# Per-sample conditional channel mixing, then adapter-selected projection, both added residually

A Trainium2 kernel in raw Bass, and a series of changes to it. Each change is traced through the code, then its result is given.

The kernel sorts the 128 samples by adapter id into steps of at most two samples and writes a table of sample, group and chunk numbers that every engine but GpSimd reads. In each step the tensor engine mixes channels through a block-diagonal `w0`, the vector engine adds `x_in` to form `x1`, and `x1` is transposed and split into hi and lo parts. Adapter weights arrive in chunks of 128 rows through two `w_nat` buffers, are transposed into `wt_ps`, and are kept as `w_hi` and `w_lo` in a buffer chosen by group parity. `sum_y` accumulates three products per block into `y_ps`, `make_y` adds `x1`, and the scalar engine stores `y`. Counting semaphores order all of this; some start above zero, so that the first wait on a free buffer is met at once.

## The reference

~~~python
import numpy as np
import jax
import jax.numpy as jnp
def _softmax(x, axis=-1):
    return jax.nn.softmax(x, axis=axis)
def _gelu(x):
    return jax.nn.gelu(x, approximate=True)
def _silu(x):
    return jax.nn.silu(x)
def _sigmoid(x):
    return jax.nn.sigmoid(x)
def _layernorm(x, axis=-1, eps=1e-05):
    m = jnp.mean(x, axis=axis, keepdims=True)
    v = jnp.var(x, axis=axis, keepdims=True)
    return (x - m) / jnp.sqrt(v + eps)
def _scatter_add(tgt, idx, src, axis=0):
    return tgt.at[idx].add(src)
def _segment_sum(src, seg, n):
    return jax.ops.segment_sum(src, seg, n)
kernel_name = 'mk_cond_resid_d2_seqx_r4_3e3668'
def setup_inputs(seed: int=0):
    np.random.seed(seed)
    _w = jnp.asarray
    def _rec_inputs():
        import jax
        import jax.numpy as jnp
        _rk = jax.random.key(seed)
        x = -7.109e-05 + 0.9999 * jax.random.normal(jax.random.fold_in(_rk, 1), (128, 64, 1024), jnp.float32)
        _lenS = 64 - jax.random.randint(jax.random.fold_in(_rk, 7), (128,), 0, max(1, 64 // 4) + 1, jnp.int32)
        _lenS2 = 64 - jax.random.randint(jax.random.fold_in(_rk, 8), (128,), 0, max(1, 64 // 4) + 1, jnp.int32)
        itok_B_0_15 = jax.random.randint(jax.random.fold_in(_rk, 11), (128,), 0, 16, jnp.int32)
        itok_B_3_7 = jax.random.randint(jax.random.fold_in(_rk, 12), (128,), 3, 8, jnp.int32)
        return (x, itok_B_0_15, itok_B_3_7)
    x, itok_B_0_15, itok_B_3_7 = _rec_inputs()
    def _L0_cond_setup():
        import jax, jax.numpy as jnp
        import numpy as np
        NUM_CONDITIONS = 16
        IN_CH = 64
        OUT_CH = 64
        B = 64
        T = 1024
        key = jax.random.key(seed)
        k_x, k_w, k_c = jax.random.split(key, 3)
        x = jax.random.normal(k_x, (B, IN_CH, T), dtype=jnp.float32)
        bound = float(np.sqrt(6.0 / IN_CH))
        weights = jax.random.uniform(k_w, (NUM_CONDITIONS, IN_CH, OUT_CH), dtype=jnp.float32, minval=-bound, maxval=bound)
        condition = jax.random.randint(k_c, (B,), 0, NUM_CONDITIONS, dtype=jnp.int64)
        return {'x': x, 'weights': weights, 'condition': condition}
    _L0_cond_all = _L0_cond_setup()
    _L0_cond_in = {k: v for k, v in _L0_cond_all.items() if k in ('weights',)}
    del _L0_cond_all
    def _L1_cond_setup():
        import jax, jax.numpy as jnp
        import numpy as np
        MAX_LORAS, OUT, IN = (8, 1024, 1024)
        B, S = (4, 512)
        key = jax.random.key(seed)
        k1, k2, k3 = jax.random.split(key, 3)
        x = jax.random.normal(k1, (B, S, IN), dtype=jnp.float32)
        weight = jax.random.normal(k2, (MAX_LORAS, OUT, IN), dtype=jnp.float32) * 0.02
        adapter_ids = jax.random.randint(k3, (B,), 0, MAX_LORAS, dtype=jnp.int32)
        return {'x': x, 'weight': weight, 'adapter_ids': adapter_ids}
    _L1_cond_all = _L1_cond_setup()
    _L1_cond_in = {k: v for k, v in _L1_cond_all.items() if k in ('weight',)}
    del _L1_cond_all
    return {'x': x, 'itok_B_0_15': itok_B_0_15, 'itok_B_3_7': itok_B_3_7, 'L0_cond_weights': _L0_cond_in['weights'], 'L1_cond_weight': _L1_cond_in['weight']}
def reference(x, itok_B_0_15, itok_B_3_7, L0_cond_weights, L1_cond_weight):
    import jax
    import jax.numpy as jnp
    def _L0_cond_ref(x, weights, condition):
        import jax, jax.numpy as jnp
        import numpy as np
        NUM_CONDITIONS = 16
        IN_CH = 64
        OUT_CH = 64
        B = 64
        T = 1024
        W = weights[condition]
        return jnp.einsum('bct,bcd->bdt', x, W)
    def _L1_cond_ref(x, weight, adapter_ids):
        import jax, jax.numpy as jnp
        import numpy as np
        MAX_LORAS, OUT, IN = (8, 1024, 1024)
        B, S = (4, 512)
        w = weight[adapter_ids]
        return jnp.einsum('bsi,boi->bso', x, w)
    x = x + _L0_cond_ref(x, L0_cond_weights, itok_B_0_15)
    x = x + _L1_cond_ref(x, L1_cond_weight, itok_B_3_7)
    return x
_drawn_inputs = setup_inputs
def setup_inputs(seed=0):
    import zlib
    import numpy as np
    out = dict(_drawn_inputs(seed))
    spreads = {}
    factors = {}
    for name, (base, spread) in spreads.items():
        noise = np.random.default_rng([zlib.crc32(name.encode()), seed]).standard_normal(out[name].shape)
        drawn = base * np.exp(spread * noise) if base else spread * noise
        out[name] = jnp.asarray(drawn.astype(out[name].dtype))
    for name, factor in factors.items():
        out[name] = (out[name] * factor).astype(out[name].dtype)
    return out
~~~

## The kernel

This version passes the check below.

~~~python
from contextlib import ExitStack
import concourse.bass as bass
from concourse import mybir
P = 128
ALU = mybir.AluOpType
ACT = mybir.ActivationFunctionType
AX_X = mybir.AxisListType.X
F32 = mybir.dt.float32
F32R = mybir.dt.float32r
I32 = mybir.dt.int32
FIELDS = 8
SAMPLE_A, SAMPLE_B, COND_A, COND_B, GROUP, CHUNKS_BEFORE, CHUNKS, STORES = range(FIELDS)
def conditional_residual_kernel(nc, x, cond_ids, adapter_ids, cond_w, adapter_w, out):
    B, C, T = x.shape
    NCOND = cond_w.shape[0]
    NAD, O, _ = adapter_w.shape
    KT = T // P
    CHUNKS_PER_GROUP = O // P
    HALF = 512
    NH = T // HALF
    TPB = HALF // P
    assert B == P and 2 * C == P and T == O == 2 * HALF
    x_rows = x.rearrange("b c t -> (b c) t")
    out_rows = out.rearrange("b c t -> (b c) t")
    cond_rows = cond_w.rearrange("n c d -> (n c) d")
    adapter_rows = adapter_w.rearrange("n o i -> (n o) i")
    with ExitStack() as ctx:
        def sb(name, shape, dt=F32):
            return ctx.enter_context(nc.sbuf_tensor(name, shape, dt))
        def bank(name):
            return ctx.enter_context(nc.psum_tensor(name, [P, HALF], F32))
        def sem(name):
            return ctx.enter_context(nc.semaphore(name))
        w_hi = sb("w_hi", [P, 2, KT, O], F32R)
        w_lo = sb("w_lo", [P, 2, KT, O], F32R)
        w_nat = [sb(f"w_nat{q}", [P, T]) for q in range(2)]
        x_in = [sb(f"x_in{h}", [P, T]) for h in range(2)]
        w0 = [sb(f"w0_{h}", [P, P]) for h in range(2)]
        x1 = [sb(f"x1_{h}", [P, T]) for h in range(2)]
        x1t_hi = [sb(f"x1t_hi{h}", [P, KT, P], F32R) for h in range(2)]
        x1t_lo = [sb(f"x1t_lo{h}", [P, KT, P], F32R) for h in range(2)]
        y = [sb(f"y{h}", [P, T]) for h in range(2)]
        ids_i = sb("ids_i", [P, 2], I32)
        ids = sb("ids", [P, 2])
        wrap = sb("wrap", [P, 2])
        wrapped = sb("wrapped", [P, 2])
        col_i = sb("col_i", [P, P], I32)
        row_i = sb("row_i", [P, 1], I32)
        col = sb("col", [P, P])
        col2 = sb("col2", [P, P])
        row = sb("row", [P, 1])
        before = sb("before", [P, P])
        ones = sb("ones", [P, P])
        ident = sb("ident", [P, P])
        member = sb("member", [P, NAD])
        looked = sb("looked", [P, 3, NAD])
        picked = sb("picked", [P, 3, NAD])
        own = sb("own", [P, 3])
        pairs_i = sb("pairs_i", [P, NAD], I32)
        cnt = sb("cnt", [P, 2, NAD])
        sums = [sb(f"sums{k}", [P, 2, NAD]) for k in range(3)]
        pos = sb("pos", [P, 1])
        vals = sb("vals", [P, 5])
        hot = [sb(f"hot{k}", [P, P]) for k in range(2)]
        got = sb("got", [P, 2, 5])
        absent = sb("absent", [P, 1])
        fill = sb("fill", [P, 2])
        rank = sb("rank", [P, 4])
        table = sb("table", [P, FIELDS])
        table_i = sb("table_i", [P, FIELDS], I32)
        slot_row = sb("slot_row", [1, P + 1, FIELDS], I32)
        is_group = sb("is_group", [1, NAD, NAD])
        used_id = sb("used_id", [1, NAD])
        group_id = sb("group_id", [1, NAD])
        group_row = sb("group_row", [1, NAD], I32)
        steps_f = sb("steps_f", [1, 1])
        steps_i = sb("steps_i", [1, 2], I32)
        y_ps = [bank(f"y_ps{n}") for n in range(NH)]
        x1_ps = [bank(f"x1_ps{n}") for n in range(NH)]
        x1t_ps = [bank(f"x1t_ps{n}") for n in range(NH)]
        wt_ps = [bank(f"wt_ps{n}") for n in range(NH)]
        ids_loaded = sem("ids_loaded")
        consts_made = sem("consts_made")
        dve_step = sem("dve_step")
        counted = sem("counted")
        hot_made = sem("hot_made")
        gathered = sem("gathered")
        table_made = sem("table_made")
        table_moved = sem("table_moved")
        groups_ready = sem("groups_ready")
        table_ready = sem("table_ready")
        x_loaded = [sem(f"x_loaded{h}") for h in range(2)]
        chunk_loaded = [sem(f"chunk_loaded{q}") for q in range(2)]
        chunk_turned = sem("chunk_turned")
        chunk_hi_made = sem("chunk_hi_made")
        chunk_lo_made = sem("chunk_lo_made")
        x1_summed = sem("x1_summed")
        x1_made = sem("x1_made")
        x1_turned = sem("x1_turned")
        x1t_hi_made = sem("x1t_hi_made")
        x1t_lo_made = sem("x1t_lo_made")
        y_summed = sem("y_summed")
        y_made = sem("y_made")
        all_done = sem("all_done")
        y_stored = [sem(f"y_stored{h}") for h in range(2)]
        TURNED_AHEAD, LO_AHEAD, Y_AHEAD, STORED_AHEAD = 3, 2, 1, 16
        PER_X = 4 * 16
        def look(eng, s, *fields):
            top = {SAMPLE_A: B - 1, SAMPLE_B: B - 1, COND_A: NCOND - 1, COND_B: NCOND - 1,
                   GROUP: NAD - 1, CHUNKS_BEFORE: NAD * CHUNKS_PER_GROUP,
                   CHUNKS: NAD * CHUNKS_PER_GROUP, STORES: 2}
            return [eng.value_load(slot_row[0:1, bass.ds(s + 1, 1), f:f + 1].rearrange("p a b -> p (a b)"),
                                   min_val=0, max_val=top[f]) for f in fields]
        def look_steps(eng):
            return eng.value_load(steps_i[0:1, 1:2], min_val=B // 4, max_val=(B // 2 + NAD // 2 + 1) // 2)
        block = ctx.enter_context(nc.Block())
        @block.gpsimd
        def _(pool):
            nc.gpsimd.iota(col_i[:], [[1, P]], base=0, channel_multiplier=0).then_inc(consts_made, 1)
            nc.gpsimd.iota(row_i[:], [[0, 1]], base=0, channel_multiplier=1).then_inc(consts_made, 1)
            nc.gpsimd.memset(ones[:], 1.0).then_inc(consts_made, 1)
            pool.wait_ge(consts_made, 3)
            nc.gpsimd.affine_select(out=before[:], in_=ones[:], compare_op=ALU.is_gt, fill=0.0, base=0,
                                    pattern=[[1, P]], channel_multiplier=-1).then_inc(consts_made, 1)
            nc.gpsimd.affine_select(out=ident[:], in_=ones[:], compare_op=ALU.is_equal, fill=0.0, base=0,
                                    pattern=[[1, P]], channel_multiplier=-1).then_inc(consts_made, 1)
            for h in range(2):
                nc.gpsimd.memset(w0[h][:], 0.0).then_inc(consts_made, 1)
            nc.gpsimd.memset(slot_row[:, 0, :], 0).then_inc(consts_made, 1)
        CONSTS = 8
        @block.sync
        def _(sp):
            with nc.allow_non_contiguous_dma(reason="one index per partition"):
                sp.dma_start(ids_i[:, 0:1], adapter_ids.rearrange("(b u) -> b u", u=1)).then_inc(ids_loaded, 16)
                sp.dma_start(ids_i[:, 1:2], cond_ids.rearrange("(b u) -> b u", u=1)).then_inc(ids_loaded, 16)
            sp.wait_ge(table_made, 1)
            sp.dma_start(slot_row[:, 1:P + 1, :], table_i[:]).then_inc(table_moved, 16)
            sp.wait_ge(table_ready, 1)
            sp.wait_ge(consts_made, CONSTS)
            def load_x(s, h):
                a, b, ca, cb = look(sp, s, SAMPLE_A, SAMPLE_B, COND_A, COND_B)
                sp.dma_start(x_in[h][0:C, :], x_rows[bass.ds(a * C, C), :]).then_inc(x_loaded[h], 16)
                sp.dma_start(x_in[h][C:P, :], x_rows[bass.ds(b * C, C), :]).then_inc(x_loaded[h], 16)
                sp.dma_start(w0[h][0:C, 0:C], cond_rows[bass.ds(ca * C, C), :]).then_inc(x_loaded[h], 16)
                sp.dma_start(w0[h][C:P, C:P], cond_rows[bass.ds(cb * C, C), :]).then_inc(x_loaded[h], 16)
            def load_chunks(s):
                first, last = look(sp, s, CHUNKS_BEFORE, CHUNKS)
                with sp.If(last > first):
                    with sp.Fori(first, last) as k:
                        group = k // CHUNKS_PER_GROUP
                        ad = sp.value_load(group_row[0:1, bass.ds(group, 1)], min_val=0, max_val=NAD - 1)
                        src = adapter_rows[bass.ds((ad * CHUNKS_PER_GROUP + k % CHUNKS_PER_GROUP) * P, P), :]
                        with sp.If(k % 2 < 1):
                            sp.wait_ge(chunk_turned, 2 * k - 2 + TURNED_AHEAD)
                            sp.dma_start(w_nat[0][:], src).then_inc(chunk_loaded[0], 16)
                        with sp.Else():
                            sp.wait_ge(chunk_turned, 2 * k - 2 + TURNED_AHEAD)
                            sp.dma_start(w_nat[1][:], src).then_inc(chunk_loaded[1], 16)
            steps = look_steps(sp)
            for h in range(2):
                load_x(h, h)
            load_chunks(0)
            with sp.Fori(0, steps) as j:
                for h in range(2):
                    sp.wait_ge(x1_made, 4 * j + 2 * h + 2)
                    load_x(2 * j + h + 2, h)
                    load_chunks(2 * j + h + 1)
            for h in range(2):
                sp.wait_ge(x_loaded[h], PER_X * steps + PER_X)
            sp.sem_inc(all_done, 1)
        @block.tensor
        def _(pe):
            pe.sem_inc(chunk_turned, TURNED_AHEAD)
            pe.wait_ge(consts_made, CONSTS)
            pe.wait_ge(dve_step, 5)
            nc.tensor.matmul(x1_ps[0][:, 0:NAD], before[:], member[:], start=True, stop=True)
            nc.tensor.matmul(x1_ps[1][:, 0:NAD], ones[:], member[:], start=True, stop=True).then_inc(counted, 1)
            pe.wait_ge(hot_made, 1)
            nc.tensor.matmul(x1t_ps[0][:, 0:5], hot[0][:], vals[:], start=True, stop=True)
            nc.tensor.matmul(x1t_ps[1][:, 0:5], hot[1][:], vals[:], start=True, stop=True).then_inc(gathered, 1)
            pe.wait_ge(table_ready, 1)
            def sum_x1(s, h, n_uses):
                pe.wait_ge(x_loaded[h], PER_X * n_uses)
                for n in range(NH):
                    if s is not None:
                        pe.wait_ge(x1_made, 2 * s - 1 + n)
                    nc.tensor.matmul(x1_ps[n][:], w0[h][:], x_in[h][:, n * HALF:(n + 1) * HALF],
                                     start=True, stop=True).then_inc(x1_summed, 1)
            def turn_x1(s, h):
                for n in range(NH):
                    pe.wait_ge(x1_made, (2 * s if s is not None else 0) + n + 1)
                    if s is not None:
                        pe.wait_ge(x1t_lo_made, 2 * s - 1 + n)
                    for t in range(TPB):
                        c = n * TPB + t
                        mm = nc.tensor.transpose(x1t_ps[n][:, t * P:(t + 1) * P], x1[h][:, c * P:(c + 1) * P],
                                                 ident[:])
                    mm.then_inc(x1_turned, 1)
            def turn_chunk(k, q):
                pe.wait_ge(chunk_loaded[q], 16 * (k // 2) + 16)
                for n in range(NH):
                    pe.wait_ge(chunk_lo_made, 2 * k - 1 + n + LO_AHEAD)
                    for t in range(TPB):
                        c = n * TPB + t
                        mm = nc.tensor.transpose(wt_ps[n][:, t * P:(t + 1) * P], w_nat[q][:, c * P:(c + 1) * P],
                                                 ident[:])
                    mm.then_inc(chunk_turned, 1)
            def turn_chunks(first, last):
                with pe.If(last > first):
                    with pe.Fori(first, last) as k:
                        with pe.If(k % 2 < 1):
                            turn_chunk(k, 0)
                        with pe.Else():
                            turn_chunk(k, 1)
            def sum_y(h, n, buf):
                for t in range(KT):
                    whi = w_hi[:, bass.ds(buf, 1), t, n * HALF:(n + 1) * HALF].rearrange("p a o -> p (a o)")
                    wlo = w_lo[:, bass.ds(buf, 1), t, n * HALF:(n + 1) * HALF].rearrange("p a o -> p (a o)")
                    nc.tensor.matmul(y_ps[n][:], x1t_hi[h][:, t, :], whi, start=(t == 0), stop=False)
                    nc.tensor.matmul(y_ps[n][:], x1t_hi[h][:, t, :], wlo, start=False, stop=False)
                    mm = nc.tensor.matmul(y_ps[n][:], x1t_lo[h][:, t, :], whi, start=False, stop=(t == KT - 1))
                mm.then_inc(y_summed, 1)
            steps = look_steps(pe)
            sum_x1(None, 0, 1)
            turn_x1(None, 0)
            with pe.Fori(0, steps) as j:
                for h in range(2):
                    s = 2 * j + h
                    group, first, last = look(pe, s, GROUP, CHUNKS_BEFORE, CHUNKS)
                    buf = pe.snap(group % 2, min_val=0, max_val=1)
                    turn_chunks(first, last)
                    sum_x1(s + 1, 1 - h, j + 1 + h)
                    pe.wait_ge(x1t_lo_made, 4 * j + 2 * h + 2)
                    pe.wait_ge(chunk_lo_made, 2 * CHUNKS_PER_GROUP * group + 2 * CHUNKS_PER_GROUP + LO_AHEAD)
                    pe.wait_ge(y_made, 4 * j + 2 * h + Y_AHEAD)
                    sum_y(h, 0, buf)
                    turn_x1(s + 1, 1 - h)
                    sum_y(h, 1, buf)
        @block.scalar
        def _(act):
            for h in range(2):
                act.sem_inc(y_stored[h], STORED_AHEAD)
            act.wait_ge(table_ready, 1)
            def keep_x1t_hi(s, h):
                for n in range(NH):
                    act.wait_ge(x1_turned, (2 * s if s is not None else 0) + n + 1)
                    nc.scalar.activation(x1t_hi[h][:, n * TPB:(n + 1) * TPB, :],
                                         x1t_ps[n][:].rearrange("p (t m) -> p t m", t=TPB),
                                         ACT.Copy).then_inc(x1t_hi_made, 1)
            def keep_chunks_hi(first, last):
                with act.If(last > first):
                    with act.Fori(first, last) as k:
                        buf = (k // CHUNKS_PER_GROUP) % 2
                        at = bass.ds((k % CHUNKS_PER_GROUP) * P, P)
                        for n in range(NH):
                            act.wait_ge(chunk_turned, 2 * k + n + 1 + TURNED_AHEAD)
                            nc.scalar.activation(
                                w_hi[:, bass.ds(buf, 1), n * TPB:(n + 1) * TPB, at].rearrange("p a t m -> p (a t) m"),
                                wt_ps[n][:].rearrange("p (t m) -> p t m", t=TPB), ACT.Copy).then_inc(chunk_hi_made, 1)
            steps = look_steps(act)
            keep_x1t_hi(None, 0)
            with act.Fori(0, steps) as j:
                for h in range(2):
                    s = 2 * j + h
                    a, b, first, last, stores = look(act, s, SAMPLE_A, SAMPLE_B, CHUNKS_BEFORE, CHUNKS, STORES)
                    keep_chunks_hi(first, last)
                    keep_x1t_hi(s + 1, 1 - h)
                    with act.If(stores > 0):
                        act.wait_ge(y_made, 4 * j + 2 * h + 2 + Y_AHEAD)
                        act.dma_start(out_rows[bass.ds(a * C, C), :], y[h][0:C, :]).then_inc(y_stored[h], 16)
                    with act.Else():
                        act.sem_inc(y_stored[h], 16)
                    with act.If(stores > 1):
                        act.wait_ge(y_made, 4 * j + 2 * h + 2 + Y_AHEAD)
                        act.dma_start(out_rows[bass.ds(b * C, C), :], y[h][C:P, :]).then_inc(y_stored[h], 16)
                    with act.Else():
                        act.sem_inc(y_stored[h], 16)
            for h in range(2):
                act.wait_ge(y_stored[h], 32 * steps + STORED_AHEAD)
            act.sem_inc(all_done, 1)
        @block.vector
        def _(dve):
            chain = [0]
            def link(ins):
                chain[0] += 1
                ins.then_inc(dve_step, 1)
                dve.wait_ge(dve_step, chain[0])
            dve.sem_inc(chunk_lo_made, LO_AHEAD)
            dve.sem_inc(y_made, Y_AHEAD)
            dve.wait_ge(consts_made, CONSTS)
            dve.wait_ge(ids_loaded, 32)
            link(nc.vector.tensor_copy(ids[:], ids_i[:]))
            for f, n in ((0, NAD), (1, NCOND)):
                nc.vector.tensor_scalar(wrap[:, f:f + 1], ids[:, f:f + 1], 0.0, float(n), ALU.is_lt, ALU.mult)
            link(nc.vector.tensor_copy(row[:], row_i[:]))
            link(nc.vector.tensor_tensor(wrapped[:], ids[:], wrap[:], ALU.add))
            for f, n in ((0, NAD), (1, NCOND)):
                nc.vector.tensor_scalar(ids[:, f:f + 1], wrapped[:, f:f + 1], 0.0, float(n - 1), ALU.max, ALU.min)
            nc.vector.tensor_scalar(col2[:], col_i[:], 2.0, None, ALU.mult)
            link(nc.vector.tensor_copy(col[:], col_i[:]))
            link(nc.vector.tensor_scalar(member[:], col[:, 0:NAD], ids[:, 0:1], None, ALU.is_equal))
            dve.wait_ge(counted, 1)
            nc.vector.tensor_copy(looked[:, 0, :], x1_ps[0][:, 0:NAD])
            nc.vector.tensor_scalar(cnt[:, 1, :], x1_ps[1][:, 0:NAD], 1.0, None, ALU.min)
            link(nc.vector.tensor_scalar(pairs_i[:], x1_ps[1][:, 0:NAD], 1.0, None, ALU.add))
            link(nc.vector.tensor_scalar(pairs_i[:], pairs_i[:], 1, None, ALU.logical_shift_right))
            link(nc.vector.tensor_copy(cnt[:, 0, :], pairs_i[:]))
            src = cnt
            for k, step in enumerate((1, 2, 4)):
                nc.vector.tensor_copy(sums[k][:, :, 0:step], src[:, :, 0:step])
                link(nc.vector.tensor_tensor(sums[k][:, :, step:NAD], src[:, :, step:NAD], src[:, :, 0:NAD - step],
                                             ALU.add))
                src = sums[k]
            link(nc.vector.tensor_tensor(looked[:, 1:3, :], src[:], cnt[:], ALU.subtract))
            nc.vector.tensor_tensor(is_group[:], looked[0:1, 2:3, :].to_broadcast([1, NAD, NAD]),
                                    col[0:1, 0:NAD].rearrange("p (g u) -> p g u", u=1).to_broadcast([1, NAD, NAD]),
                                    ALU.is_equal)
            link(nc.vector.tensor_tensor(used_id[:], cnt[0:1, 1, :], col[0:1, 0:NAD], ALU.mult))
            link(nc.vector.tensor_tensor(is_group[:], is_group[:],
                                         used_id[:].rearrange("p (u a) -> p u a", u=1).to_broadcast([1, NAD, NAD]),
                                         ALU.mult))
            link(nc.vector.tensor_reduce(group_id[:], is_group[:], AX_X, ALU.add))
            nc.vector.tensor_copy(group_row[:], group_id[:])
            link(nc.vector.tensor_scalar(steps_i[:, 0:1], src[0:1, 0, NAD - 1:NAD], 1.0, None, ALU.add))
            link(nc.vector.tensor_scalar(steps_i[:, 1:2], steps_i[:, 0:1], 1, None, ALU.logical_shift_right))
            link(nc.vector.tensor_tensor(picked[:], looked[:],
                                         member[:].rearrange("p (u a) -> p u a", u=1).to_broadcast([P, 3, NAD]),
                                         ALU.mult))
            link(nc.vector.tensor_reduce(own[:], picked[:], AX_X, ALU.add))
            link(nc.vector.scalar_tensor_tensor(out=pos[:], in0=own[:, 1:2], scalar=2.0, in1=own[:, 0:1],
                                                op0=ALU.mult, op1=ALU.add))
            nc.vector.tensor_copy(vals[:, 0:1], row[:])
            nc.vector.tensor_copy(vals[:, 1:2], ids[:, 1:2])
            nc.vector.tensor_copy(vals[:, 2:4], own[:, 1:3])
            nc.vector.memset(vals[:, 4:5], 1.0)
            nc.vector.tensor_scalar(hot[0][:], col2[:], pos[:, 0:1], None, ALU.is_equal)
            nc.vector.tensor_scalar(hot[1][:], col2[:], 1.0, pos[:, 0:1], ALU.add, ALU.is_equal).then_inc(hot_made, 1)
            dve.wait_ge(gathered, 1)
            nc.vector.tensor_copy(got[:, 0, :], x1t_ps[0][:, 0:5])
            link(nc.vector.tensor_copy(got[:, 1, :], x1t_ps[1][:, 0:5]))
            link(nc.vector.tensor_scalar(absent[:], got[:, 1, 4:5], -1.0, 1.0, ALU.mult, ALU.add))
            link(nc.vector.tensor_scalar(fill[:], got[:, 0, 0:2], absent[:, 0:1], None, ALU.mult))
            nc.vector.tensor_tensor(table[:, SAMPLE_B:SAMPLE_B + 1], got[:, 1, 0:1], fill[:, 0:1], ALU.add)
            nc.vector.tensor_tensor(table[:, COND_B:COND_B + 1], got[:, 1, 1:2], fill[:, 1:2], ALU.add)
            nc.vector.tensor_copy(table[:, SAMPLE_A:SAMPLE_A + 1], got[:, 0, 0:1])
            nc.vector.tensor_copy(table[:, COND_A:COND_A + 1], got[:, 0, 1:2])
            nc.vector.tensor_copy(table[:, GROUP:GROUP + 1], got[:, 0, 3:4])
            nc.vector.memset(table[:, CHUNKS_BEFORE:CHUNKS_BEFORE + 1], 0.0)
            nc.vector.tensor_tensor(table[:, STORES:STORES + 1], got[:, 0, 4:5], got[:, 1, 4:5], ALU.add)
            link(nc.vector.tensor_tensor(rank[:, 0:1], row[:], got[:, 0, 2:3], ALU.subtract))
            nc.vector.tensor_scalar(rank[:, 1:2], rank[:, 0:1], float(CHUNKS_PER_GROUP), float(CHUNKS_PER_GROUP),
                                    ALU.min, ALU.add)
            link(nc.vector.tensor_scalar(rank[:, 3:4], src[:, 1, NAD - 1:NAD], float(CHUNKS_PER_GROUP), None, ALU.mult))
            link(nc.vector.scalar_tensor_tensor(out=rank[:, 2:3], in0=got[:, 0, 3:4], scalar=float(CHUNKS_PER_GROUP),
                                                in1=rank[:, 1:2], op0=ALU.mult, op1=ALU.add))
            link(nc.vector.tensor_tensor(rank[:, 0:1], rank[:, 2:3], rank[:, 3:4], ALU.min))
            link(nc.vector.tensor_tensor(table[:, CHUNKS:CHUNKS + 1], rank[:, 0:1], got[:, 0, 4:5], ALU.mult))
            nc.vector.tensor_copy(table_i[:], table[:]).then_inc(table_made, 1)
            dve.wait_ge(table_moved, 16)
            nc.vector.tensor_copy(slot_row[:, 1:P + 1, CHUNKS_BEFORE], slot_row[:, 0:P, CHUNKS]).then_inc(table_ready, 1)
            dve.wait_ge(table_ready, 1)
            def make_x1(s, h):
                for n in range(NH):
                    cols = slice(n * HALF, (n + 1) * HALF)
                    dve.wait_ge(x1_summed, (2 * s if s is not None else 0) + n + 1)
                    nc.vector.tensor_tensor(x1[h][:, cols], x1_ps[n][:], x_in[h][:, cols], ALU.add).then_inc(x1_made, 1)
            def keep_x1t_lo(s, h):
                for n in range(NH):
                    dve.wait_ge(x1t_hi_made, (2 * s if s is not None else 0) + n + 1)
                    nc.vector.tensor_tensor(x1t_lo[h][:, n * TPB:(n + 1) * TPB, :],
                                            x1t_ps[n][:].rearrange("p (t m) -> p t m", t=TPB),
                                            x1t_hi[h][:, n * TPB:(n + 1) * TPB, :].bitcast(F32),
                                            ALU.subtract).then_inc(x1t_lo_made, 1)
            def keep_chunks_lo(first, last):
                with dve.If(last > first):
                    with dve.Fori(first, last) as k:
                        buf = (k // CHUNKS_PER_GROUP) % 2
                        at = bass.ds((k % CHUNKS_PER_GROUP) * P, P)
                        for n in range(NH):
                            dve.wait_ge(chunk_hi_made, 2 * k + n + 1)
                            lo = w_lo[:, bass.ds(buf, 1), n * TPB:(n + 1) * TPB, at].rearrange("p a t m -> p (a t) m")
                            hi = w_hi[:, bass.ds(buf, 1), n * TPB:(n + 1) * TPB, at].rearrange("p a t m -> p (a t) m")
                            nc.vector.tensor_tensor(lo, wt_ps[n][:].rearrange("p (t m) -> p t m", t=TPB),
                                                    hi.bitcast(F32), ALU.subtract).then_inc(chunk_lo_made, 1)
            def make_y(j, h, n):
                cols = slice(n * HALF, (n + 1) * HALF)
                dve.wait_ge(y_summed, 4 * j + 2 * h + n + 1)
                nc.vector.tensor_tensor(y[h][:, cols], y_ps[n][:], x1[h][:, cols], ALU.add).then_inc(y_made, 1)
            steps = look_steps(dve)
            make_x1(None, 0)
            keep_x1t_lo(None, 0)
            with dve.Fori(0, steps) as j:
                for h in range(2):
                    s = 2 * j + h
                    first, last = look(dve, s, CHUNKS_BEFORE, CHUNKS)
                    keep_chunks_lo(first, last)
                    dve.wait_ge(y_made, 4 * j + 2 * h + Y_AHEAD)
                    make_x1(s + 1, 1 - h)
                    dve.wait_ge(y_stored[h], 32 * j + STORED_AHEAD)
                    make_y(j, h, 0)
                    keep_x1t_lo(s + 1, 1 - h)
                    make_y(j, h, 1)
_INS = ['x', 'itok_B_0_15', 'itok_B_3_7', 'L0_cond_weights', 'L1_cond_weight']
_OUTS = [((128, 64, 1024), 'float32')]
def kernel(**inputs):
    import numpy as _np
    import concourse.bacc as _bacc
    from concourse import mybir as _mybir
    from concourse.bass_utils import run_bass_kernel_spmd as _run
    nc = _bacc.Bacc("TRN2", target_bir_lowering=False, num_devices=1)
    arrays, args = {}, []
    for name in _INS:
        a = _np.ascontiguousarray(inputs[name])
        arrays[f"in_{name}_dram"] = a
        args.append(nc.dram_tensor(f"in_{name}_dram", a.shape, _mybir.dt.from_np(a.dtype), kind="ExternalInput").ap())
    for i, (shape, dtype) in enumerate(_OUTS):
        dt = _mybir.dt.from_np(_np.dtype(dtype))
        args.append(nc.dram_tensor(f"out_{i}_dram", shape, dt, kind="ExternalOutput").ap())
    conditional_residual_kernel(nc, *args)
    r = _run(nc, [arrays], core_ids=[0])
    got = tuple(r.results[0][f"out_{i}_dram"] for i in range(len(_OUTS)))
    return got[0]
~~~

## The check

Each version is built for the chip and then run in the instruction-level simulator with its race detector on. The run must end, and the outputs must be finite and agree with the reference within bounds. A version can fail by a data race (a PSUM bank conflict among them), a semaphore race, a deadlock, NaN or inf, wrong values, a read of memory that it has not written, or a refusal by the build. The simulator fills memory that was never written with NaN and refuses most reads of bytes that still belong to an earlier tile.

## Change 1, to the kernel above

~~~diff
--- before.py
+++ after.py
@@ -103,7 +103,6 @@
         y_made = sem("y_made")
         all_done = sem("all_done")
         y_stored = [sem(f"y_stored{h}") for h in range(2)]
-        TURNED_AHEAD, LO_AHEAD, Y_AHEAD, STORED_AHEAD = 3, 2, 1, 16
         PER_X = 4 * 16
         def look(eng, s, *fields):
             top = {SAMPLE_A: B - 1, SAMPLE_B: B - 1, COND_A: NCOND - 1, COND_B: NCOND - 1,
@@ -151,10 +150,10 @@
                         ad = sp.value_load(group_row[0:1, bass.ds(group, 1)], min_val=0, max_val=NAD - 1)
                         src = adapter_rows[bass.ds((ad * CHUNKS_PER_GROUP + k % CHUNKS_PER_GROUP) * P, P), :]
                         with sp.If(k % 2 < 1):
-                            sp.wait_ge(chunk_turned, 2 * k - 2 + TURNED_AHEAD)
+                            sp.wait_ge(chunk_turned, 2 * k)
                             sp.dma_start(w_nat[0][:], src).then_inc(chunk_loaded[0], 16)
                         with sp.Else():
-                            sp.wait_ge(chunk_turned, 2 * k - 2 + TURNED_AHEAD)
+                            sp.wait_ge(chunk_turned, 2 * k)
                             sp.dma_start(w_nat[1][:], src).then_inc(chunk_loaded[1], 16)
             steps = look_steps(sp)
             for h in range(2):
@@ -170,7 +169,7 @@
             sp.sem_inc(all_done, 1)
         @block.tensor
         def _(pe):
-            pe.sem_inc(chunk_turned, TURNED_AHEAD)
+            pe.sem_inc(chunk_turned, 2)
             pe.wait_ge(consts_made, CONSTS)
             pe.wait_ge(dve_step, 5)
             nc.tensor.matmul(x1_ps[0][:, 0:NAD], before[:], member[:], start=True, stop=True)
@@ -199,7 +198,7 @@
             def turn_chunk(k, q):
                 pe.wait_ge(chunk_loaded[q], 16 * (k // 2) + 16)
                 for n in range(NH):
-                    pe.wait_ge(chunk_lo_made, 2 * k - 1 + n + LO_AHEAD)
+                    pe.wait_ge(chunk_lo_made, 2 * k + n)
                     for t in range(TPB):
                         c = n * TPB + t
                         mm = nc.tensor.transpose(wt_ps[n][:, t * P:(t + 1) * P], w_nat[q][:, c * P:(c + 1) * P],
@@ -231,15 +230,13 @@
                     turn_chunks(first, last)
                     sum_x1(s + 1, 1 - h, j + 1 + h)
                     pe.wait_ge(x1t_lo_made, 4 * j + 2 * h + 2)
-                    pe.wait_ge(chunk_lo_made, 2 * CHUNKS_PER_GROUP * group + 2 * CHUNKS_PER_GROUP + LO_AHEAD)
-                    pe.wait_ge(y_made, 4 * j + 2 * h + Y_AHEAD)
+                    pe.wait_ge(chunk_lo_made, 2 * CHUNKS_PER_GROUP * group + 2 * CHUNKS_PER_GROUP + 1)
+                    pe.wait_ge(y_made, 4 * j + 2 * h)
                     sum_y(h, 0, buf)
                     turn_x1(s + 1, 1 - h)
                     sum_y(h, 1, buf)
         @block.scalar
         def _(act):
-            for h in range(2):
-                act.sem_inc(y_stored[h], STORED_AHEAD)
             act.wait_ge(table_ready, 1)
             def keep_x1t_hi(s, h):
                 for n in range(NH):
@@ -253,7 +250,7 @@
                         buf = (k // CHUNKS_PER_GROUP) % 2
                         at = bass.ds((k % CHUNKS_PER_GROUP) * P, P)
                         for n in range(NH):
-                            act.wait_ge(chunk_turned, 2 * k + n + 1 + TURNED_AHEAD)
+                            act.wait_ge(chunk_turned, 2 * k + n + 3)
                             nc.scalar.activation(
                                 w_hi[:, bass.ds(buf, 1), n * TPB:(n + 1) * TPB, at].rearrange("p a t m -> p (a t) m"),
                                 wt_ps[n][:].rearrange("p (t m) -> p t m", t=TPB), ACT.Copy).then_inc(chunk_hi_made, 1)
@@ -266,18 +263,16 @@
                     keep_chunks_hi(first, last)
                     keep_x1t_hi(s + 1, 1 - h)
                     with act.If(stores > 0):
-                        act.wait_ge(y_made, 4 * j + 2 * h + 2 + Y_AHEAD)
+                        act.wait_ge(y_made, 4 * j + 2 * h + 2)
                         act.dma_start(out_rows[bass.ds(a * C, C), :], y[h][0:C, :]).then_inc(y_stored[h], 16)
                     with act.Else():
                         act.sem_inc(y_stored[h], 16)
                     with act.If(stores > 1):
-                        act.wait_ge(y_made, 4 * j + 2 * h + 2 + Y_AHEAD)
                         act.dma_start(out_rows[bass.ds(b * C, C), :], y[h][C:P, :]).then_inc(y_stored[h], 16)
                     with act.Else():
                         act.sem_inc(y_stored[h], 16)
             for h in range(2):
-                act.wait_ge(y_stored[h], 32 * steps + STORED_AHEAD)
-            act.sem_inc(all_done, 1)
+                act.wait_ge(y_stored[h], 32 * steps)
         @block.vector
         def _(dve):
             chain = [0]
@@ -285,8 +280,7 @@
                 chain[0] += 1
                 ins.then_inc(dve_step, 1)
                 dve.wait_ge(dve_step, chain[0])
-            dve.sem_inc(chunk_lo_made, LO_AHEAD)
-            dve.sem_inc(y_made, Y_AHEAD)
+            dve.sem_inc(chunk_lo_made, 1)
             dve.wait_ge(consts_made, CONSTS)
             dve.wait_ge(ids_loaded, 32)
             link(nc.vector.tensor_copy(ids[:], ids_i[:]))
@@ -394,9 +388,9 @@
                     s = 2 * j + h
                     first, last = look(dve, s, CHUNKS_BEFORE, CHUNKS)
                     keep_chunks_lo(first, last)
-                    dve.wait_ge(y_made, 4 * j + 2 * h + Y_AHEAD)
+                    dve.wait_ge(y_made, 4 * j + 2 * h)
                     make_x1(s + 1, 1 - h)
-                    dve.wait_ge(y_stored[h], 32 * j + STORED_AHEAD)
+                    dve.wait_ge(y_stored[h], 32 * j)
                     make_y(j, h, 0)
                     keep_x1t_lo(s + 1, 1 - h)
                     make_y(j, h, 1)
~~~

The change drops the AHEAD constants, renumbering initial counts and thresholds of `chunk_turned`, `chunk_lo_made`, `y_made` and `y_stored`, and removes the second store's `y_made` wait and the scalar engine's `all_done` increment. Two things are to be checked: whether each renumbered wait still implies the completed work its buffer needs, and whether every store of `y[h][C:P, :]` follows both `make_y` halves.

`chunk_turned` starts at 2 and gains 2 per chunk. Loading chunk k reuses the buffer of chunk k - 2, whose last half brings the count to 2 + 2(k - 1) = 2k, the loader's threshold. Half n of chunk k brings it to 2k + n + 3, which is what `keep_chunks_hi` awaits. `chunk_lo_made` starts at 1: half n of chunk k - 1 gives 2k + n, as `turn_chunk` asks before reusing `wt_ps[n]`, and a finished group gives 16 * group + 17, as the wait before `sum_y` asks. `y_made` and `y_stored` start at 0. Before step 2j + h there are 4j + 2h finished halves, and j earlier uses of `y[h]` give 32 each. Each wait therefore still names its event exactly.

`stores` is the sum of two presence flags, so it is 0, 1 or 2. A step with `stores > 1` has already passed the wait for 4j + 2h + 2 under `stores > 0` on the same sequencer, and that count includes both `make_y` halves. No wait reads `all_done`.

Verdict: it passes the check.

Result: the version passed the check.

## Change 2, on top of change 1

~~~diff
--- before.py
+++ after.py
@@ -166,10 +166,8 @@
                     load_chunks(2 * j + h + 1)
             for h in range(2):
                 sp.wait_ge(x_loaded[h], PER_X * steps + PER_X)
-            sp.sem_inc(all_done, 1)
         @block.tensor
         def _(pe):
-            pe.sem_inc(chunk_turned, 2)
             pe.wait_ge(consts_made, CONSTS)
             pe.wait_ge(dve_step, 5)
             nc.tensor.matmul(x1_ps[0][:, 0:NAD], before[:], member[:], start=True, stop=True)
@@ -250,7 +248,7 @@
                         buf = (k // CHUNKS_PER_GROUP) % 2
                         at = bass.ds((k % CHUNKS_PER_GROUP) * P, P)
                         for n in range(NH):
-                            act.wait_ge(chunk_turned, 2 * k + n + 3)
+                            act.wait_ge(chunk_turned, 2 * k + n + 1)
                             nc.scalar.activation(
                                 w_hi[:, bass.ds(buf, 1), n * TPB:(n + 1) * TPB, at].rearrange("p a t m -> p (a t) m"),
                                 wt_ps[n][:].rearrange("p (t m) -> p t m", t=TPB), ACT.Copy).then_inc(chunk_hi_made, 1)
@@ -268,11 +266,13 @@
                     with act.Else():
                         act.sem_inc(y_stored[h], 16)
                     with act.If(stores > 1):
+                        act.wait_ge(y_made, 4 * j + 2 * h + 2)
                         act.dma_start(out_rows[bass.ds(b * C, C), :], y[h][C:P, :]).then_inc(y_stored[h], 16)
                     with act.Else():
                         act.sem_inc(y_stored[h], 16)
             for h in range(2):
                 act.wait_ge(y_stored[h], 32 * steps)
+            act.sem_inc(all_done, 1)
         @block.vector
         def _(dve):
             chain = [0]
~~~

The change removes the initial `chunk_turned` increment, lowers the scalar engine's threshold by two, keeps the loader's `2 * k`, restores the second store's wait and moves the `all_done` increment to the scalar engine. Two things are to be checked: whether the loader's `chunk_turned` wait can always be met by chunks already loaded, and whether `keep_chunks_hi` reads each `wt_ps` half only after its transposes.

`chunk_turned` now starts at 0 and gains 2 per chunk, so `sp.wait_ge(chunk_turned, 2 * k)` asks for chunks 0 to k - 1 to be turned, and for nothing when k is 0. Their loads stand earlier on the sync engine. `turn_chunk` for chunk k - 1 needs that load and the subtractions of chunk k - 2. To reach it, the tensor engine needs `x_in` only up to the current step, and before `load_chunks(s)` the loader has issued `load_x` up to step s + 1. So nothing behind chunk k is needed and the wait is met. It also covers chunk k - 2, whose buffer is overwritten.

Half n of chunk k is four transposes, and the last one increments the count to 2k + n + 1. TensorE finishes matmuls in program order, so the scalar threshold 2k + n + 1 means that all four are in `wt_ps[n]`.

The second store's wait repeats a count already reached under `stores > 0`, and no wait reads `all_done`.

Verdict: it passes the check.

Result: the version passed the check.

## Change 3, to the kernel above

~~~diff
--- before.py
+++ after.py
@@ -231,8 +231,8 @@
                     turn_chunks(first, last)
                     sum_x1(s + 1, 1 - h, j + 1 + h)
                     pe.wait_ge(x1t_lo_made, 4 * j + 2 * h + 2)
-                    pe.wait_ge(chunk_lo_made, 2 * CHUNKS_PER_GROUP * group + 2 * CHUNKS_PER_GROUP + LO_AHEAD)
-                    pe.wait_ge(y_made, 4 * j + 2 * h + Y_AHEAD)
+                    pe.wait_ge(chunk_lo_made, 2 * CHUNKS_PER_GROUP * group + 2 * CHUNKS_PER_GROUP + 1)
+                    pe.wait_ge(y_made, 4 * j + 2 * h)
                     sum_y(h, 0, buf)
                     turn_x1(s + 1, 1 - h)
                     sum_y(h, 1, buf)
~~~

The change lowers by one each of the two thresholds, on `chunk_lo_made` and `y_made`, that the tensor engine waits for before `sum_y(h, 0, buf)`. Two things are to be checked: whether every `w_lo` column is written before the `sum_y` call that reads it, and whether `make_y` has read each `y_ps` bank before `sum_y` overwrites it.

`chunk_lo_made` starts at 2, so the threshold 16 * group + 17 means 16 * group + 15 finished halves: all of the group but the last half of its eighth chunk. Chunk c of a group fills output columns 128c to 128c + 127. `sum_y(h, 0, buf)` reads columns 0 to 511, chunks 0 to 3, which are complete at 16 * group + 8 halves. `sum_y(h, 1, buf)` reads chunks 4 to 7, but it stands after `turn_x1(s + 1, 1 - h)`, which waits for `x1_made` of step s + 1. The vector engine issues that `make_x1` after `keep_chunks_lo`, and the Trainium skill (PSUM — Partial Sum Buffer) calls its queue strict FIFO, so the last `w_lo` half is in place.

`y_made` starts at 1, so 4j + 2h means 4j + 2h - 1 halves, ending with the previous step's half 0. That frees `y_ps[0]`. `y_ps[1]` is written after `turn_x1`, whose `x1_made` comes from a `make_x1` placed behind `dve.wait_ge(y_made, 4 * j + 2 * h + Y_AHEAD)`, which counts half 1 too.

Verdict: it passes the check.

Result: the version passed the check.

## Change 4, on top of change 3

~~~diff
--- before.py
+++ after.py
@@ -231,7 +231,7 @@
                     turn_chunks(first, last)
                     sum_x1(s + 1, 1 - h, j + 1 + h)
                     pe.wait_ge(x1t_lo_made, 4 * j + 2 * h + 2)
-                    pe.wait_ge(chunk_lo_made, 2 * CHUNKS_PER_GROUP * group + 2 * CHUNKS_PER_GROUP + 1)
+                    pe.wait_ge(chunk_lo_made, 2 * CHUNKS_PER_GROUP * group + 2 * CHUNKS_PER_GROUP)
                     pe.wait_ge(y_made, 4 * j + 2 * h)
                     sum_y(h, 0, buf)
                     turn_x1(s + 1, 1 - h)
~~~

The change lowers by one more the `chunk_lo_made` threshold that the tensor engine waits for before `sum_y(h, 0, buf)`. Two things are to be checked: whether the `w_lo` columns read by `sum_y(h, 0, buf)` are complete at the new count, and whether those of the group's last chunk are ordered before `sum_y(h, 1, buf)` by the waits in `turn_x1`.

`chunk_lo_made` starts at `LO_AHEAD` = 2, so the new threshold 16 * group + 16 stands for 16 * group + 14 subtracted halves, that is, chunks 0 to 6 of the group. `sum_y(h, 0, buf)` reads output columns 0 to 511. A chunk fills 128 columns, so it needs chunks 0 to 3, or 16 * group + 8 halves, and six halves remain in hand.

`sum_y(h, 1, buf)` reads columns 512 to 1023, including the eighth chunk. In a group's first step `CHUNKS` is 8 * group + 8, so that chunk belongs to this step or an earlier one. In the vector program `keep_chunks_lo(first, last)` stands before `make_x1(s + 1, 1 - h)`. `turn_x1` waits for `x1_made` at 2(s + 1) + n + 1. With n = 0 that is 2s + 3, a count that only half 0 of this `make_x1` brings. VectorE's queue is strict FIFO, so both `w_lo` halves of the chunk precede it. Each subtraction waited for `chunk_hi_made`, so `w_hi` is covered as well. The tensor engine issues `sum_y(h, 1, buf)` after these waits.

Verdict: it passes the check.

Result: the version passed the check.

## Change 5, on top of change 1

~~~diff
--- before.py
+++ after.py
@@ -268,11 +268,13 @@
                     with act.Else():
                         act.sem_inc(y_stored[h], 16)
                     with act.If(stores > 1):
+                        act.wait_ge(y_made, 4 * j + 2 * h + 2)
                         act.dma_start(out_rows[bass.ds(b * C, C), :], y[h][C:P, :]).then_inc(y_stored[h], 16)
                     with act.Else():
                         act.sem_inc(y_stored[h], 16)
             for h in range(2):
                 act.wait_ge(y_stored[h], 32 * steps)
+            act.sem_inc(all_done, 1)
         @block.vector
         def _(dve):
             chain = [0]
@@ -388,7 +390,6 @@
                     s = 2 * j + h
                     first, last = look(dve, s, CHUNKS_BEFORE, CHUNKS)
                     keep_chunks_lo(first, last)
-                    dve.wait_ge(y_made, 4 * j + 2 * h)
                     make_x1(s + 1, 1 - h)
                     dve.wait_ge(y_stored[h], 32 * j)
                     make_y(j, h, 0)
~~~

The change restores the second store's `y_made` wait and the scalar engine's `all_done` increment, and removes the vector engine's `y_made` wait before `make_x1(s + 1, 1 - h)`. Two things are to be checked: whether the previous step's `make_y` reads of `x1[1 - h]` are ordered before `make_x1` overwrites it, and whether `make_y` has read each `y_ps` bank before `sum_y` rewrites it.

For odd s, `make_y(j, 0, 0)` of step s - 1 reads `x1[0]`, and `make_x1(s + 1, 0)` overwrites it. The write now waits only for `x1_summed`. The tensor engine issues that `sum_x1` before its own `y_made` wait of step s. The latest vector work it has awaited is `x1_made` = 2s + 2, in `turn_x1`, and the `make_x1` half behind that count stands directly before the reading `make_y`. `keep_chunks_lo` brings an order, through the scalar engine's `y_made` wait, only when the step has chunks. Chunks grow by `min(rank, 8)`, so none are new from rank 9 on. With 128 ids over five adapters, some group has 26 samples and 13 steps, so ranks 9 to 12 include an odd s. There no wait orders the read before the write.

`y_ps` is safe: `pe.wait_ge(y_made, 4 * j + 2 * h)` counts both halves of every earlier step.

The pair sits on one strict FIFO queue with three vector instructions between, so a chip's values should not suffer. The write of `x1[0]` still races under the check.

Verdict: it fails with a data race.

Result: the version failed with a data race.

~~~text
RaceCondition: Single-core race (core 0)
WRITE(x1_0) without proper synchronization with prior op READ(x1_0) which is DVE instruction #144, but this WRITE is only synchronized with DVE instructions through #143.
Prior Instruction I-1951 : DVE TensorTensor wait:S[y_summed]>=R[DVE_tmp_1948] out=[dt.float32@y0_set:[[1024, 128], [1, 512]]] in=[dt.float32@y_ps0_set:[[512, 128], [1, 512]], dt.float32@x1_0_set:[[1024, 128], [1, 512]]] op=AluOpType.add  update:S[y_made]++1
Current Instruction I-2046 : DVE TensorTensor wait:S[x1_summed]>=R[DVE_tmp_2043] out=[dt.float32@x1_0_set:[[1024, 128], [1, 512]]] in=[dt.float32@x1_ps0_set:[[512, 128], [1, 512]], dt.float32@x_in0_set:[[1024, 128], [1, 512]]] op=AluOpType.add  update:S[x1_made]++1
~~~

## Change 6, to the kernel above

~~~diff
--- before.py
+++ after.py
@@ -271,7 +271,7 @@
                     with act.Else():
                         act.sem_inc(y_stored[h], 16)
                     with act.If(stores > 1):
-                        act.wait_ge(y_made, 4 * j + 2 * h + 2 + Y_AHEAD)
+                        act.wait_ge(y_made, 4 * j + 2 * h + 2)
                         act.dma_start(out_rows[bass.ds(b * C, C), :], y[h][C:P, :]).then_inc(y_stored[h], 16)
                     with act.Else():
                         act.sem_inc(y_stored[h], 16)
~~~

The change drops `Y_AHEAD` from the `y_made` threshold that guards the second output store, while the first store's wait and the initial count stay. Two things are to be checked: whether the wait under `stores > 0` has run whenever `stores > 1` holds, and whether both column halves of `y[h][C:P, :]` are written before the second store reads them.

`table[:, STORES:STORES + 1]` is the sum of two presence flags, so `stores` is 0, 1 or 2, and it is loaded once per step for both branches. A value above 1 is also above 0. The scalar engine has therefore run the first branch, with its wait for 4j + 2h + 2 + `Y_AHEAD`, before it comes to the second.

`y_made` starts at `Y_AHEAD` = 1 and gains 2 per step. Before step 2j + h it can stand at 4j + 2h + 1. Half 0 brings 4j + 2h + 2 and half 1 brings 4j + 2h + 3. The lowered threshold taken alone would admit the store after half 0. The first branch waits for 4j + 2h + 3, and the count never falls, so both `make_y` halves of `y[h][C:P, :]` are complete before the second `act.dma_start` is issued. The next writer of `y[h]` waits for `y_stored[h]`, which includes this store's 16, so the data also stay until they have been read.

Verdict: it passes the check.

Result: the version passed the check.

## Change 7, on top of change 1

~~~diff
--- before.py
+++ after.py
@@ -250,7 +250,7 @@
                         buf = (k // CHUNKS_PER_GROUP) % 2
                         at = bass.ds((k % CHUNKS_PER_GROUP) * P, P)
                         for n in range(NH):
-                            act.wait_ge(chunk_turned, 2 * k + n + 3)
+                            act.wait_ge(chunk_turned, 2 * k + n + 1)
                             nc.scalar.activation(
                                 w_hi[:, bass.ds(buf, 1), n * TPB:(n + 1) * TPB, at].rearrange("p a t m -> p (a t) m"),
                                 wt_ps[n][:].rearrange("p (t m) -> p t m", t=TPB), ACT.Copy).then_inc(chunk_hi_made, 1)
@@ -262,17 +262,19 @@
                     a, b, first, last, stores = look(act, s, SAMPLE_A, SAMPLE_B, CHUNKS_BEFORE, CHUNKS, STORES)
                     keep_chunks_hi(first, last)
                     keep_x1t_hi(s + 1, 1 - h)
+                    act.wait_ge(y_made, 4 * j + 2 * h + 2)
                     with act.If(stores > 0):
-                        act.wait_ge(y_made, 4 * j + 2 * h + 2)
                         act.dma_start(out_rows[bass.ds(a * C, C), :], y[h][0:C, :]).then_inc(y_stored[h], 16)
                     with act.Else():
                         act.sem_inc(y_stored[h], 16)
                     with act.If(stores > 1):
+                        act.wait_ge(y_made, 4 * j + 2 * h + 2)
                         act.dma_start(out_rows[bass.ds(b * C, C), :], y[h][C:P, :]).then_inc(y_stored[h], 16)
                     with act.Else():
                         act.sem_inc(y_stored[h], 16)
             for h in range(2):
                 act.wait_ge(y_stored[h], 32 * steps)
+            act.sem_inc(all_done, 1)
         @block.vector
         def _(dve):
             chain = [0]
~~~

The change lowers the scalar engine's `chunk_turned` threshold by two, adds an unconditional `y_made` wait in place of the first store's, restores the second store's wait and restores the `all_done` increment. Two things are to be checked: whether `y_made` reaches its threshold in steps without stores, and whether `keep_chunks_hi` reads each `wt_ps` half only after that half's transposes.

`make_y(j, h, 0)` and `make_y(j, h, 1)` stand in the vector loop under no branch, so `y_made` gains 2 in every step and reaches 4j + 2h + 2 whether or not the step stores. They need `y_stored[h]` from earlier steps, and the conversions by `keep_chunks_hi` and `keep_x1t_hi`, which the scalar engine issues before the moved wait. That place holds.

`pe.sem_inc(chunk_turned, 2)` is still in the tensor program, so half n of chunk k brings the count to 2k + n + 3. The scalar engine now waits for 2k + n + 1, two short, which is one whole chunk. For chunk 0 the thresholds are 1 and 2, and the initial 2 meets both before any transpose.

After `keep_x1t_hi(None, 0)` nothing else holds the scalar engine back. The tensor engine must still wait for `chunk_loaded[0]` and issue four transposes into `wt_ps[0]`. No earlier instruction writes that bank, since the table matmuls use `x1_ps` and `x1t_ps`. The activation therefore reads parts of `wt_ps[0]` that were never written.

Verdict: it reads memory that it has not written, or goes out of bounds.

Result: the version read memory that it had not written, or went out of bounds.

~~~text
RuntimeError: Attempt to read data for psum tensor wt_ps0 (id: 7) accessed memory that's partially uninitialized
~~~

## Change 8, on top of change 2

~~~diff
--- before.py
+++ after.py
@@ -101,7 +101,6 @@
         x1t_lo_made = sem("x1t_lo_made")
         y_summed = sem("y_summed")
         y_made = sem("y_made")
-        all_done = sem("all_done")
         y_stored = [sem(f"y_stored{h}") for h in range(2)]
         PER_X = 4 * 16
         def look(eng, s, *fields):
@@ -150,11 +149,10 @@
                         ad = sp.value_load(group_row[0:1, bass.ds(group, 1)], min_val=0, max_val=NAD - 1)
                         src = adapter_rows[bass.ds((ad * CHUNKS_PER_GROUP + k % CHUNKS_PER_GROUP) * P, P), :]
                         with sp.If(k % 2 < 1):
-                            sp.wait_ge(chunk_turned, 2 * k)
                             sp.dma_start(w_nat[0][:], src).then_inc(chunk_loaded[0], 16)
                         with sp.Else():
-                            sp.wait_ge(chunk_turned, 2 * k)
                             sp.dma_start(w_nat[1][:], src).then_inc(chunk_loaded[1], 16)
+                        sp.wait_ge(chunk_turned, 2 * k)
             steps = look_steps(sp)
             for h in range(2):
                 load_x(h, h)
@@ -260,19 +258,17 @@
                     a, b, first, last, stores = look(act, s, SAMPLE_A, SAMPLE_B, CHUNKS_BEFORE, CHUNKS, STORES)
                     keep_chunks_hi(first, last)
                     keep_x1t_hi(s + 1, 1 - h)
+                    act.wait_ge(y_made, 4 * j + 2 * h + 2)
                     with act.If(stores > 0):
-                        act.wait_ge(y_made, 4 * j + 2 * h + 2)
                         act.dma_start(out_rows[bass.ds(a * C, C), :], y[h][0:C, :]).then_inc(y_stored[h], 16)
                     with act.Else():
                         act.sem_inc(y_stored[h], 16)
                     with act.If(stores > 1):
-                        act.wait_ge(y_made, 4 * j + 2 * h + 2)
                         act.dma_start(out_rows[bass.ds(b * C, C), :], y[h][C:P, :]).then_inc(y_stored[h], 16)
                     with act.Else():
                         act.sem_inc(y_stored[h], 16)
             for h in range(2):
                 act.wait_ge(y_stored[h], 32 * steps)
-            act.sem_inc(all_done, 1)
         @block.vector
         def _(dve):
             chain = [0]
@@ -388,7 +384,6 @@
                     s = 2 * j + h
                     first, last = look(dve, s, CHUNKS_BEFORE, CHUNKS)
                     keep_chunks_lo(first, last)
-                    dve.wait_ge(y_made, 4 * j + 2 * h)
                     make_x1(s + 1, 1 - h)
                     dve.wait_ge(y_stored[h], 32 * j)
                     make_y(j, h, 0)
~~~

The change removes `all_done`, moves the loader's `chunk_turned` wait after each chunk load, replaces both stores' `y_made` waits with one ahead of them, and drops the vector engine's `y_made` wait. Two things are to be checked: whether each `w_nat` buffer is fully transposed before its next load, and whether `make_y` reads of `x1[1 - h]` are ordered before `make_x1` overwrites it.

`chunk_turned` starts at 0, and the loader now waits for 2k after issuing chunk k. Chunk k is thus issued once 2(k - 1) is reached, which is both halves of chunks 0 to k - 2. The buffer `w_nat[k % 2]` last held chunk k - 2, so it is free.

`make_y(j, 0, 0)` reads `x1[0]` in an even step s - 1, and in step s `make_x1(s + 1, 0)` overwrites it behind a wait for `x1_summed` alone. When it issued that `sum_x1`, the tensor engine had awaited `x1_made` only up to 2s + 2, a vector instruction just ahead of that `make_y`; its `y_made` wait comes later. The scalar engine's `y_made` wait of step s - 1 reaches the vector engine before that write only through `chunk_hi_made`, when step s has chunks. A group's chunk count stops growing after rank 8. Five adapters share 128 ids, so one group has at least 13 steps and some odd step among ranks 9 to 12 has none. There the overwrite of `x1[0]` races with the read. The queue is strict FIFO and three instructions lie between, so a chip's values should survive, but the check's rule is broken.

Verdict: it fails with a data race.

Result: the version failed with a data race.

~~~text
RaceCondition: Single-core race (core 0)
WRITE(x1_0) without proper synchronization with prior op READ(x1_0) which is DVE instruction #144, but this WRITE is only synchronized with DVE instructions through #143.
Prior Instruction I-1927 : DVE TensorTensor wait:S[y_summed]>=R[DVE_tmp_1924] out=[dt.float32@y0_set:[[1024, 128], [1, 512]]] in=[dt.float32@y_ps0_set:[[512, 128], [1, 512]], dt.float32@x1_0_set:[[1024, 128], [1, 512]]] op=AluOpType.add  update:S[y_made]++1
Current Instruction I-2022 : DVE TensorTensor wait:S[x1_summed]>=R[DVE_tmp_2019] out=[dt.float32@x1_0_set:[[1024, 128], [1, 512]]] in=[dt.float32@x1_ps0_set:[[512, 128], [1, 512]], dt.float32@x_in0_set:[[1024, 128], [1, 512]]] op=AluOpType.add  update:S[x1_made]++1
~~~

## Change 9, on top of change 6

~~~diff
--- before.py
+++ after.py
@@ -271,7 +271,6 @@
                     with act.Else():
                         act.sem_inc(y_stored[h], 16)
                     with act.If(stores > 1):
-                        act.wait_ge(y_made, 4 * j + 2 * h + 2)
                         act.dma_start(out_rows[bass.ds(b * C, C), :], y[h][C:P, :]).then_inc(y_stored[h], 16)
                     with act.Else():
                         act.sem_inc(y_stored[h], 16)
~~~

The change removes the `y_made` wait inside the `stores > 1` branch, leaving the one inside the `stores > 0` branch as the only such wait before the output stores. Two things are to be checked: whether every step that takes the second branch has also taken the first, and whether that branch's threshold covers both `make_y` halves of `y[h][C:P, :]`.

`stores` is loaded once per step from the `STORES` field, which adds the presence flags of the step's two samples: 0, 1 or 2. The second branch needs 2, and 2 also satisfies `stores > 0`. The two branches follow each other on the scalar sequencer, so in any step with a second store the wait of the first branch has already been passed.

That wait is `act.wait_ge(y_made, 4 * j + 2 * h + 2 + Y_AHEAD)`, or 4j + 2h + 3. `y_made` starts at 1 through `dve.sem_inc(y_made, Y_AHEAD)`. The 2j + h earlier steps add 4j + 2h and this step's halves add 2, so the threshold is reached only when `make_y(j, h, 0)` and `make_y(j, h, 1)` have both finished. Each half writes all 128 partitions of its 512 columns, so rows 0 to C - 1 and rows C to P - 1 become ready together. One wait thus serves both stores, and `y_stored[h]` keeps the vector engine from rewriting `y[h]` before both have landed.

Verdict: it passes the check.

Result: the version passed the check.

## Change 10, on top of change 1

This one passes the check and is taken as given; later changes start from it.

~~~diff
--- before.py
+++ after.py
@@ -268,11 +268,13 @@
                     with act.Else():
                         act.sem_inc(y_stored[h], 16)
                     with act.If(stores > 1):
+                        act.wait_ge(y_made, 4 * j + 2 * h + 2)
                         act.dma_start(out_rows[bass.ds(b * C, C), :], y[h][C:P, :]).then_inc(y_stored[h], 16)
                     with act.Else():
                         act.sem_inc(y_stored[h], 16)
             for h in range(2):
                 act.wait_ge(y_stored[h], 32 * steps)
+            act.sem_inc(all_done, 1)
         @block.vector
         def _(dve):
             chain = [0]
~~~

## Change 11, on top of change 10

~~~diff
--- before.py
+++ after.py
@@ -262,8 +262,8 @@
                     a, b, first, last, stores = look(act, s, SAMPLE_A, SAMPLE_B, CHUNKS_BEFORE, CHUNKS, STORES)
                     keep_chunks_hi(first, last)
                     keep_x1t_hi(s + 1, 1 - h)
+                    act.wait_ge(y_made, 4 * j + 2 * h + 2)
                     with act.If(stores > 0):
-                        act.wait_ge(y_made, 4 * j + 2 * h + 2)
                         act.dma_start(out_rows[bass.ds(a * C, C), :], y[h][0:C, :]).then_inc(y_stored[h], 16)
                     with act.Else():
                         act.sem_inc(y_stored[h], 16)
~~~

The change moves the first store's `y_made` wait out of the `stores > 0` branch, so that the scalar engine waits in every step. Two things are to be checked: whether `y_made` reaches this threshold in steps that store nothing, and whether `make_y` can reach it without a `y_stored` increment that the scalar engine issues only after the moved wait.

`make_y(j, h, 0)` and `make_y(j, h, 1)` stand in the vector loop outside any branch, and `y_made` starts at 0. Every step adds 2, so step 2j + h ends at 4j + 2h + 2, also when `stores` is 0. Such a step has group 0 and no chunks in its table row, so the tensor engine's chunk wait is already met and both `sum_y` calls still run.

`make_y(j, h, 0)` waits for `y_stored[h]` at 32j. Each of the j earlier uses of `y[h]` supplies 32, by stores or by the `act.sem_inc(y_stored[h], 16)` branches, all issued in scalar iterations before this one. The rest of what `make_y` needs from this iteration of the scalar engine is `chunk_hi_made` for this step's chunks and `x1t_hi_made` for step s + 1. `keep_chunks_hi(first, last)` and `keep_x1t_hi(s + 1, 1 - h)` both stand before the moved wait. Nothing issued after the wait is needed to satisfy it, so no circle forms.

Verdict: it passes the check.

Result: the version passed the check.

## Change 12, on top of change 10

~~~diff
--- before.py
+++ after.py
@@ -268,7 +268,6 @@
                     with act.Else():
                         act.sem_inc(y_stored[h], 16)
                     with act.If(stores > 1):
-                        act.wait_ge(y_made, 4 * j + 2 * h + 2)
                         act.dma_start(out_rows[bass.ds(b * C, C), :], y[h][C:P, :]).then_inc(y_stored[h], 16)
                     with act.Else():
                         act.sem_inc(y_stored[h], 16)
~~~

The change removes the `y_made` wait inside the `stores > 1` branch and keeps the wait with the same threshold inside the `stores > 0` branch. Two things are to be checked: whether the remaining wait's count covers both `make_y` halves of `y[h][C:P, :]`, and whether the `stores > 0` branch runs in every step where the second store is issued.

`y_made` starts at 0 and gains one from each `make_y`, two per step. When `make_y(j, h, 1)` finishes, the 2j + h earlier steps have given 4j + 2h and this step 2. The remaining `act.wait_ge(y_made, 4 * j + 2 * h + 2)` is therefore met only after both 512-column halves. Each half writes `y[h][:, cols]` on all 128 partitions, so partitions C to P - 1, which the second store reads, are covered as well as those of the first store.

`stores` adds two presence flags and is loaded once per step. The second store is issued only when it is 2, and then `stores > 0` holds, so the scalar sequencer has passed the wait a few instructions earlier. No later instruction can undo the fact: the next `make_y` into `y[h]` waits for `y_stored[h]` at 32 per earlier use, which includes the 16 of this second store. Both stores read finished data.

Verdict: it passes the check.

Result: the version passed the check.
